# Rescheduling of the per-engine step plans: lookup preparation, first-block table splitting, tile interleaving and the last block's tail

A Trainium2 kernel in raw Bass, reviewed for correctness before it was run.

## The reference

~~~python
import numpy as np
import jax
import jax.numpy as jnp
def _softmax(x, axis=-1):
    return jax.nn.softmax(x, axis=axis)
def _gelu(x):
    return jax.nn.gelu(x, approximate=True)
def _silu(x):
    return jax.nn.silu(x)
def _sigmoid(x):
    return jax.nn.sigmoid(x)
def _layernorm(x, axis=-1, eps=1e-05):
    m = jnp.mean(x, axis=axis, keepdims=True)
    v = jnp.var(x, axis=axis, keepdims=True)
    return (x - m) / jnp.sqrt(v + eps)
def _scatter_add(tgt, idx, src, axis=0):
    return tgt.at[idx].add(src)
def _segment_sum(src, seg, n):
    return jax.ops.segment_sum(src, seg, n)
kernel_name = 'mk_dlrm_tower_d1_rec_r8_c86f00'
def setup_inputs(seed: int=0):
    np.random.seed(seed)
    _w = jnp.asarray
    def _rec_inputs():
        import jax
        import jax.numpy as jnp
        _tk = jax.random.key(seed)
        ids = jnp.stack([jax.random.randint(jax.random.fold_in(_tk, 200 + f), (2048,), 0, v, jnp.int32) for f, v in enumerate([1250, 125000, 1000, 1000, 1250, 12500, 1000, 12500, 1000, 1000, 1000, 12500, 1000, 1250, 1000, 1000, 12500, 12500, 12500, 1250, 1250, 12500, 1250, 12500, 1000, 1000])], axis=1)
        tbl_0 = 0.05 * jax.random.normal(jax.random.fold_in(_tk, 500 + 0), (1250, 128), jnp.float32)
        tbl_1 = 0.05 * jax.random.normal(jax.random.fold_in(_tk, 500 + 1), (125000, 128), jnp.float32)
        tbl_2 = 0.05 * jax.random.normal(jax.random.fold_in(_tk, 500 + 2), (1000, 128), jnp.float32)
        tbl_3 = 0.05 * jax.random.normal(jax.random.fold_in(_tk, 500 + 3), (1000, 128), jnp.float32)
        tbl_4 = 0.05 * jax.random.normal(jax.random.fold_in(_tk, 500 + 4), (1250, 128), jnp.float32)
        tbl_5 = 0.05 * jax.random.normal(jax.random.fold_in(_tk, 500 + 5), (12500, 128), jnp.float32)
        tbl_6 = 0.05 * jax.random.normal(jax.random.fold_in(_tk, 500 + 6), (1000, 128), jnp.float32)
        tbl_7 = 0.05 * jax.random.normal(jax.random.fold_in(_tk, 500 + 7), (12500, 128), jnp.float32)
        tbl_8 = 0.05 * jax.random.normal(jax.random.fold_in(_tk, 500 + 8), (1000, 128), jnp.float32)
        tbl_9 = 0.05 * jax.random.normal(jax.random.fold_in(_tk, 500 + 9), (1000, 128), jnp.float32)
        tbl_10 = 0.05 * jax.random.normal(jax.random.fold_in(_tk, 500 + 10), (1000, 128), jnp.float32)
        tbl_11 = 0.05 * jax.random.normal(jax.random.fold_in(_tk, 500 + 11), (12500, 128), jnp.float32)
        tbl_12 = 0.05 * jax.random.normal(jax.random.fold_in(_tk, 500 + 12), (1000, 128), jnp.float32)
        tbl_13 = 0.05 * jax.random.normal(jax.random.fold_in(_tk, 500 + 13), (1250, 128), jnp.float32)
        tbl_14 = 0.05 * jax.random.normal(jax.random.fold_in(_tk, 500 + 14), (1000, 128), jnp.float32)
        tbl_15 = 0.05 * jax.random.normal(jax.random.fold_in(_tk, 500 + 15), (1000, 128), jnp.float32)
        tbl_16 = 0.05 * jax.random.normal(jax.random.fold_in(_tk, 500 + 16), (12500, 128), jnp.float32)
        tbl_17 = 0.05 * jax.random.normal(jax.random.fold_in(_tk, 500 + 17), (12500, 128), jnp.float32)
        tbl_18 = 0.05 * jax.random.normal(jax.random.fold_in(_tk, 500 + 18), (12500, 128), jnp.float32)
        tbl_19 = 0.05 * jax.random.normal(jax.random.fold_in(_tk, 500 + 19), (1250, 128), jnp.float32)
        tbl_20 = 0.05 * jax.random.normal(jax.random.fold_in(_tk, 500 + 20), (1250, 128), jnp.float32)
        tbl_21 = 0.05 * jax.random.normal(jax.random.fold_in(_tk, 500 + 21), (12500, 128), jnp.float32)
        tbl_22 = 0.05 * jax.random.normal(jax.random.fold_in(_tk, 500 + 22), (1250, 128), jnp.float32)
        tbl_23 = 0.05 * jax.random.normal(jax.random.fold_in(_tk, 500 + 23), (12500, 128), jnp.float32)
        tbl_24 = 0.05 * jax.random.normal(jax.random.fold_in(_tk, 500 + 24), (1000, 128), jnp.float32)
        tbl_25 = 0.05 * jax.random.normal(jax.random.fold_in(_tk, 500 + 25), (1000, 128), jnp.float32)
        _rk = jax.random.fold_in(_tk, 7)
        r_dense_features = -0.000292821 + 1.00034 * jax.random.normal(jax.random.fold_in(_rk, 101), (2048, 128), jnp.float32)
        W_top1 = 0.0405887 * jax.random.normal(jax.random.fold_in(_tk, 801), (607, 512), jnp.float32)
        W_top2 = 0.0441942 * jax.random.normal(jax.random.fold_in(_tk, 802), (512, 256), jnp.float32)
        W_top3 = 0.0625 * jax.random.normal(jax.random.fold_in(_tk, 803), (256, 1), jnp.float32)
        b_top1 = jnp.zeros((512,), jnp.float32)
        b_top2 = jnp.zeros((256,), jnp.float32)
        return (r_dense_features, ids, tbl_0, tbl_1, tbl_2, tbl_3, tbl_4, tbl_5, tbl_6, tbl_7, tbl_8, tbl_9, tbl_10, tbl_11, tbl_12, tbl_13, tbl_14, tbl_15, tbl_16, tbl_17, tbl_18, tbl_19, tbl_20, tbl_21, tbl_22, tbl_23, tbl_24, tbl_25, W_top1, b_top1, W_top2, b_top2, W_top3)
    r_dense_features, ids, tbl_0, tbl_1, tbl_2, tbl_3, tbl_4, tbl_5, tbl_6, tbl_7, tbl_8, tbl_9, tbl_10, tbl_11, tbl_12, tbl_13, tbl_14, tbl_15, tbl_16, tbl_17, tbl_18, tbl_19, tbl_20, tbl_21, tbl_22, tbl_23, tbl_24, tbl_25, W_top1, b_top1, W_top2, b_top2, W_top3 = _rec_inputs()
    def _L0_rec_setup():
        import jax, jax.numpy as jnp
        import numpy as np
        F = 26
        _TRIU_I, _TRIU_J = np.triu_indices(F + 1, k=1)
        key = jax.random.key(seed)
        k1, k2 = jax.random.split(key)
        B, D = (4096, 128)
        dense_features = jax.random.normal(k1, (B, D), dtype=jnp.float32)
        sparse_features = jax.random.normal(k2, (B, F, D), dtype=jnp.float32)
        return {'dense_features': dense_features, 'sparse_features': sparse_features}
    _L0_rec_all = _L0_rec_setup()
    _L0_rec_in = {k: v for k, v in _L0_rec_all.items() if k in ()}
    del _L0_rec_all
    return {'r_dense_features': r_dense_features, 'ids': ids, 'tbl_0': tbl_0, 'tbl_1': tbl_1, 'tbl_2': tbl_2, 'tbl_3': tbl_3, 'tbl_4': tbl_4, 'tbl_5': tbl_5, 'tbl_6': tbl_6, 'tbl_7': tbl_7, 'tbl_8': tbl_8, 'tbl_9': tbl_9, 'tbl_10': tbl_10, 'tbl_11': tbl_11, 'tbl_12': tbl_12, 'tbl_13': tbl_13, 'tbl_14': tbl_14, 'tbl_15': tbl_15, 'tbl_16': tbl_16, 'tbl_17': tbl_17, 'tbl_18': tbl_18, 'tbl_19': tbl_19, 'tbl_20': tbl_20, 'tbl_21': tbl_21, 'tbl_22': tbl_22, 'tbl_23': tbl_23, 'tbl_24': tbl_24, 'tbl_25': tbl_25, 'W_top1': W_top1, 'b_top1': b_top1, 'W_top2': W_top2, 'b_top2': b_top2, 'W_top3': W_top3}
def reference(r_dense_features, ids, tbl_0, tbl_1, tbl_2, tbl_3, tbl_4, tbl_5, tbl_6, tbl_7, tbl_8, tbl_9, tbl_10, tbl_11, tbl_12, tbl_13, tbl_14, tbl_15, tbl_16, tbl_17, tbl_18, tbl_19, tbl_20, tbl_21, tbl_22, tbl_23, tbl_24, tbl_25, W_top1, b_top1, W_top2, b_top2, W_top3):
    import jax
    import jax.numpy as jnp
    def _L0_rec_ref(dense_features, sparse_features):
        import jax, jax.numpy as jnp
        import numpy as np
        F = 26
        _TRIU_I, _TRIU_J = np.triu_indices(F + 1, k=1)
        combined = jnp.concatenate([dense_features[:, None, :], sparse_features], axis=1)
        interactions = jnp.einsum('bfd,bgd->bfg', combined, combined)
        interactions_flat = interactions[:, _TRIU_I, _TRIU_J]
        return jnp.concatenate([dense_features, interactions_flat], axis=1)
    e = jnp.stack([tbl_0[ids[:, 0]], tbl_1[ids[:, 1]], tbl_2[ids[:, 2]], tbl_3[ids[:, 3]], tbl_4[ids[:, 4]], tbl_5[ids[:, 5]], tbl_6[ids[:, 6]], tbl_7[ids[:, 7]], tbl_8[ids[:, 8]], tbl_9[ids[:, 9]], tbl_10[ids[:, 10]], tbl_11[ids[:, 11]], tbl_12[ids[:, 12]], tbl_13[ids[:, 13]], tbl_14[ids[:, 14]], tbl_15[ids[:, 15]], tbl_16[ids[:, 16]], tbl_17[ids[:, 17]], tbl_18[ids[:, 18]], tbl_19[ids[:, 19]], tbl_20[ids[:, 20]], tbl_21[ids[:, 21]], tbl_22[ids[:, 22]], tbl_23[ids[:, 23]], tbl_24[ids[:, 24]], tbl_25[ids[:, 25]]], axis=1)
    z = _L0_rec_ref(r_dense_features, e)
    z = z.reshape(z.shape[0], -1)
    h = jnp.concatenate([z, r_dense_features], axis=1)
    h = jnp.maximum(h @ W_top1 + b_top1, 0.0)
    h = jnp.maximum(h @ W_top2 + b_top2, 0.0)
    y = h @ W_top3
    return y
_drawn_inputs = setup_inputs
def setup_inputs(seed=0):
    import zlib
    import numpy as np
    out = dict(_drawn_inputs(seed))
    spreads = {'b_top1': (0.0, 0.1), 'b_top2': (0.0, 0.1)}
    factors = {}
    for name, (base, spread) in spreads.items():
        noise = np.random.default_rng([zlib.crc32(name.encode()), seed]).standard_normal(out[name].shape)
        drawn = base * np.exp(spread * noise) if base else spread * noise
        out[name] = jnp.asarray(drawn.astype(out[name].dtype))
    for name, factor in factors.items():
        out[name] = (out[name] * factor).astype(out[name].dtype)
    return out
~~~

## The kernel before

This version passed the check below.

~~~python
from contextlib import ExitStack
import concourse.bass as bass
from concourse import mybir
F32 = mybir.dt.float32
F16 = mybir.dt.float16
BF16 = mybir.dt.bfloat16
I32 = mybir.dt.int32
ACT = mybir.ActivationFunctionType
ALU = mybir.AluOpType
P = 128
RESIDENT = (3, 8, 9, 2, 25, 10, 14, 24)
FROM_TILE = {"first": (0, 0, 0, 0, 0, 0, 0, 0), "middle": (0, 0, 0, 0, 1, 4, 4, 4), "last": (0, 0, 0, 4, 4, 4, 4, 4)}
def dlrm_tower(nc, dense, ids, ids_t, tables, w1, b1, w2, b2, w3, out):
    batch, d_emb = dense.shape
    n_tab = len(tables)
    NF = n_tab + 1
    NP = NF * (NF - 1) // 2
    TILES = batch // P
    TPB = 4
    BLOCKS = TILES // TPB
    COLS = TPB * P
    J = 4
    U = P // J
    GP = 32 * (J - 1) + NF
    H1, H2 = w2.shape
    C1, C2 = H1 // P, H2 // P
    ZC = 3
    ZK = NP // ZC
    assert d_emb == P and ZK * ZC == NP and w1.shape[0] == 2 * P + NP
    TQ = 4
    ALWAYS = [r for i, r in enumerate(RESIDENT) if not any(FROM_TILE[share][i] for share in FROM_TILE)]
    N_LOOKUPS = {share: sum(t < TPB for t in FROM_TILE[share]) for share in FROM_TILE}
    NR, NK = len(RESIDENT), N_LOOKUPS["middle"]
    turned = [f for f in range(NF) if f - 1 not in ALWAYS]
    FILLS = []
    for f in turned:
        if FILLS and len(FILLS[-1]) < TQ and FILLS[-1][-1] == f - 1:
            FILLS[-1].append(f)
        else:
            FILLS.append([f])
    T_FILLS = len(FILLS)
    def in_fill(t, k, share):
        return [f for f in FILLS[k] if f - 1 not in RESIDENT or t < FROM_TILE[share][RESIDENT.index(f - 1)]]
    for share in FROM_TILE:
        for fs in [in_fill(t, k, share) for t in range(TPB) for k in range(T_FILLS)]:
            assert fs and fs[-1] - fs[0] == len(fs) - 1
    SLOT = {f: i for i, f in enumerate(turned)}
    GQ = 4
    G_FILLS = U // GQ
    V = tables[RESIDENT[0]].shape[0]
    V_C = -(-V // P)
    V_K = V // V_C
    HALVES = 2
    HC = V_C // HALVES
    assert all(tables[r].shape[0] == V for r in RESIDENT) and V_K * V_C == V and HC * HALVES == V_C
    assert V <= 2048
    A_UNITS = -(-(NF - 1) // TQ)
    UNITS = [("rows", i) for i in range(A_UNITS)] + [("pairs", i) for i in range(ZC)] \
        + [("layer1", i) for i in range(C1)] + [("layer2", i) for i in range(C2)] + [("layer3", 0)]
    NU = len(UNITS)
    ROWS_DONE, PAIRS_DONE, L1_DONE, L2_DONE = A_UNITS, A_UNITS + ZC, A_UNITS + ZC + C1, NU - 1
    W_BANKS = 2
    G_BANKS = 3
    UNIT_ENGINE = ["VS"[i % 2] if k in ("rows", "pairs") else "S" for k, i in UNITS]
    def emptied_by(engine, n):
        return sum(e == engine for e in UNIT_ENGINE[:n])
    def halves(kind, o, count):
        return [(kind, o, h) for h in range(HALVES) if o < count]
    def row_numbers(o, count):
        return [("I", o)] if o < count else []
    def units_of(part):
        return [("W", n, part) for n in range(NU)]
    def body_steps(last=False):
        plan = []
        NK = N_LOOKUPS["last" if last else "middle"]
        for k in range(G_FILLS):
            plan.append(("G", -1, k))
            if k == 2:
                plan += [("I", 0), ("I", 1)] + halves("H", 0, NK)[:1]
            if k == 5:
                plan += halves("H", 0, NK)[1:]
        units = units_of(None)
        per_slot = [2, 2, 1, 2, 2, 1] if last else [2, 2, 1, 2, 0, 2, 1, 1, 0, 1]
        for x in range(HALVES * NK):
            o, h = divmod(x, HALVES)
            if h == 0:
                plan += row_numbers(o + 2, NK)
            plan.append(("O", o, h))
            if o + 1 < NK:
                plan.append(("H", o + 1, h))
            plan += units[:per_slot[x]]
            del units[:per_slot[x]]
        fills = [("T", 0, k) for k in range(T_FILLS)]
        for n in (1, 1, 1, 1, 1, 1) if last else (1, 2, 2, 1):
            plan += fills[:n] + units[:1]
            del fills[:n], units[:1]
        tiles = tile_steps()
        plan += tiles[:1] + [("V", None)] + tiles[1:6] + units
        if not last:
            return plan + tiles[6:]
        units = units_of(0)
        t2, t3 = [[("T", t, k) for k in range(T_FILLS)] for t in (TPB - 2, TPB - 1)]
        g2 = [("G", TPB - 2, k) for k in range(G_FILLS)]
        half_done = tiles.index(g2[0])
        late = t2[3:]
        plan += [step for step in tiles[6:half_done] if step not in late] + [("D", 0)]
        for pattern in "WWtWWtWWtW", "gWgWgWg", "WgWTWgTWTWTgWTvgT", "W":
            for step in pattern:
                plan.append(("V", 0) if step == "v" else {"W": units, "t": late, "T": t3, "g": g2}[step].pop(0))
        return plan + [("D", 1)]
    def tile_steps():
        plan = []
        for t in range(TPB - 1):
            late = G_FILLS - T_FILLS if t == TPB - 2 else 0
            for k in range(G_FILLS):
                if late <= k < T_FILLS + late:
                    plan.append(("T", t + 1, k - late))
                plan.append(("G", t, k))
        return plan + [("D", None)]
    def first_steps():
        plan = [("R", 0, 0), ("I", 0), ("H", 0, 0), ("M", 0, 0), ("R", 0, 1), ("M", 0, 1), ("H", 0, 1)]
        plan += [("I", 1)] + halves("R", 1, NR) + halves("M", 1, NR) + halves("R", 2, NR)
        for o in range(NR):
            for h in range(HALVES):
                plan.append(("O", o, h))
                for kind, ahead in (("H", 1), ("M", 2), ("R", 3)):
                    plan += halves(kind, o + ahead, NR)[h:h + 1]
            plan += row_numbers(o + 2, NR)
            if o >= NR - T_FILLS:
                plan.append(("T", 0, o - (NR - T_FILLS)))
        tiles = tile_steps()
        return plan + tiles[:-8] + [("A",)] + tiles[-8:]
    FIRST, BODY, SPLIT = first_steps(), body_steps(), body_steps(last=True)
    LAST = [("G", -1, k) for k in range(G_FILLS)] + [("P", 0), ("P", 1)] + units_of(1)[:ROWS_DONE] + [("P", 2)] \
        + units_of(1)[ROWS_DONE:PAIRS_DONE] + [("P", 3)] + units_of(1)[PAIRS_DONE:]
    with ExitStack() as ctx:
        def sb(name, shape, dt=F32):
            return ctx.enter_context(nc.sbuf_tensor(name, shape, dt))
        def bank(name):
            return ctx.enter_context(nc.psum_tensor(name, [P, 512], F32))
        def sem(name):
            return ctx.enter_context(nc.semaphore(name))
        idx = sb("idx", [P, TPB, n_tab], I32)
        rows = sb("rows", [P, TPB, len(turned), P])
        emb_t = sb("emb_t", [P, TPB, P, 32])
        dense_t = sb("dense_t", [P, COLS])
        gram = sb("gram", [P, TPB * U, NF])
        h1_pairs = sb("h1_pairs", [P, C1 * COLS])
        pair_rows = h1_pairs[:, 0:J * NP].rearrange("p (j z) -> p j z", j=J)
        h1 = h1_pairs[:].rearrange("p (c n) -> p c n", c=C1)
        h2_pairs = sb("h2_pairs", [P, ZC * COLS])
        pair_cols = h2_pairs[0:ZK, :].rearrange("p (c n) -> p c n", c=ZC)
        h2 = h2_pairs[:, 0:C2 * COLS].rearrange("p (c n) -> p c n", c=C2)
        w1z = sb("w1z", [ZK, ZC, H1])
        w1d = sb("w1d", [P, H1])
        w2s = sb("w2s", [P, C1, H2])
        w3s = sb("w3s", [P, C2])
        b1s = sb("b1s", [P, C1])
        b2s = sb("b2s", [P, C2])
        ones = sb("ones", [P, 1])
        y = sb("y", [1, COLS])
        ident = sb("ident", [P, P])
        parts_sb = sb("parts", [V_K, NR - 2, 3 * V_C * P], BF16)
        parts = [parts_sb[:, r, :] for r in range(NR - 2)] \
            + [x[0:V_K, 0:3 * V_C * P // 2].bitcast(BF16) for x in (h1_pairs, h2_pairs)]
        parts = [x.rearrange("p (i c d) -> p i c d", i=3, c=V_C) for x in parts]
        onehot = sb("onehot", [V_K, HALVES, HC, COLS], BF16)
        ids_row = sb("ids_row", [P, 2, COLS], I32)
        ids_f16 = sb("ids_f16", [P, 2, COLS], F16)
        row_i32 = sb("row_i32", [V_K, V_C], I32)
        row_f32 = sb("row_f32", [V_K, V_C])
        scratch = gram[:].rearrange("p s b -> p (s b)")
        table_in = [scratch[0:V_K, i * V_C * P:(i + 1) * V_C * P] for i in range(2)]
        rest = scratch[0:V_K, 2 * V_C * P:3 * V_C * P]
        w1_second = h1_pairs[:, C1 * COLS - H1:]
        assert 3 * V_C * P // 2 <= min(ZC * COLS, C1 * COLS - H1)
        assert TPB * U * NF >= 3 * V_C * P
        t_bank = [bank(f"t_bank{i}") for i in range(2)]
        g_bank = [bank(f"g_bank{i}") for i in range(G_BANKS)]
        w_bank = [bank(f"w_bank{i}") for i in range(W_BANKS)]
        o_bank = bank("o_bank")
        EARLY_BANKS = t_bank + g_bank[:2]
        FIRST_BANKS = [o_bank, w_bank[0]]
        LAST_BANKS = w_bank + [o_bank]
        idx_loaded = [sem(f"idx_loaded{t}") for t in range(TPB)]
        dense_loaded = [sem(f"dense_loaded{t}") for t in range(TPB)]
        gathered = [[sem(f"gathered{t}_{k}") for k in range(T_FILLS)] for t in range(TPB)]
        rows_free = sem("rows_free")
        weights_loaded = sem("weights_loaded")
        table_loaded = [[sem(f"table_loaded{i}_{h}") for h in range(HALVES)] for i in range(2)]
        high_made = sem("high_made")
        rest_made = sem("rest_made")
        mid_made = sem("mid_made")
        low_made = sem("low_made")
        ids_loaded = [sem(f"ids_loaded{i}") for i in range(2)]
        ids_turned = sem("ids_turned")
        numbers_made = sem("numbers_made")
        row_ready = sem("row_ready")
        onehot_made = sem("onehot_made")
        onehot_used = sem("onehot_used")
        looked_up = sem("looked_up")
        lookup_by_s = sem("lookup_by_s")
        ident_zeroed = sem("ident_zeroed")
        ident_ready = sem("ident_ready")
        pad_zeroed = sem("pad_zeroed")
        w1d_ready = sem("w1d_ready")
        transposed = sem("transposed")
        emb_by_v = sem("emb_by_v")
        emb_by_s = sem("emb_by_s")
        dense_t_ready = sem("dense_t_ready")
        multiplied = sem("multiplied")
        gram_by_v = sem("gram_by_v")
        gram_by_s = sem("gram_by_s")
        unit_filled = sem("unit_filled")
        unit_by_v = sem("unit_by_v")
        unit_by_s = sem("unit_by_s")
        h2_scaled = [sem(f"h2_scaled{c}") for c in range(C2 - 1)]
        h2_weighted = sem("h2_weighted")
        stored = sem("stored")
        NT = TPB * T_FILLS
        NG = TPB * G_FILLS
        assert T_FILLS % 2 == 0 and NG % 2 == 0
        N_WEIGHTS = 7
        dense_tiles = dense.rearrange("(p n) d -> p n d", n=TILES)
        ids_tiles = ids.rearrange("(p n) f -> p n f", n=TILES)
        out_tiles = out.rearrange("(p n) one -> p (n one)", n=TILES)
        def gathers(b, t, k, share):
            first, middle, last = [len([f for f in in_fill(t, k, x) if f > 0]) for x in ("first", "middle", "last")]
            return first + (middle * b if share != "last" else middle * (b - 1) + last)
        def share_of(plan):
            return "first" if plan is FIRST else "last" if plan is SPLIT else "middle"
        def lookups(b, o, first):
            return o if first else NR - NK + NK * b + o
        def rounds_done(b, part):
            return b - 1 if part is None else b
        def groups(part):
            return (0, TPB * U) if part is None else (part * TPB * U // 2, TPB * U // 2)
        def slot_loads(b, o, first):
            if first:
                return o // 2 + 1
            per_block = len(range(o % 2, NK, 2))
            return len(range(o % 2, NR, 2)) - per_block + per_block * b + o // 2 + 1
        def blocks(eng, body):
            body(0, FIRST)
            with eng.Fori(1, BLOCKS - 1) as b:
                body(b, BODY)
            body(BLOCKS - 1, SPLIT)
            body(BLOCKS, LAST)
        def half(x, h):
            return x[:, h * HC * P:(h + 1) * HC * P]
        def load_table(eng, r):
            for h in range(HALVES):
                eng.dma_start(half(table_in[r % 2], h), half(tables[RESIDENT[r]].rearrange("(q c) d -> q (c d)", c=V_C), h)
                              ).then_inc(table_loaded[r % 2][h], 16)
        def part(r, i, h):
            return half(parts[r][:, i].rearrange("p c d -> p (c d)"), h)
        def unit_banks(part):
            return w_bank if part is None else LAST_BANKS
        def unit_bank(n, part):
            kind, i = UNITS[n]
            return EARLY_BANKS[i] if part == 1 and kind == "layer1" else unit_banks(part)[n % len(unit_banks(part))]
        def lookup_bank(o, first):
            return FIRST_BANKS[o % 2] if first else o_bank
        block = ctx.enter_context(nc.Block())
        @block.sync
        def _(sp):
            def load_idx(b, t):
                sp.dma_start(idx[:, t, :], ids_tiles[:, bass.ds(b * TPB + t, 1), :].rearrange("p n f -> p (n f)")
                             ).then_inc(idx_loaded[t], 16)
            def load_dense(b, t):
                sp.dma_start(rows[:, t, 0, :], dense_tiles[:, bass.ds(b * TPB + t, 1), :].rearrange("p n d -> p (n d)")
                             ).then_inc(dense_loaded[t], 16)
            def load_tile(b, t):
                sp.wait_ge(transposed, NT * (b - 1) + T_FILLS * (t + 1))
                load_idx(b, t)
                load_dense(b, t)
            def load_block(b, share):
                load_tile(b, 0)
                load_ids(b, 0)
                load_ids(b, 1)
                for t in range(1, TPB):
                    load_tile(b, t)
                for o in range(2, N_LOOKUPS[share]):
                    load_ids(b, o)
            def load_ids(b, o, first=False):
                if not first or o >= 2:
                    sp.wait_ge(ids_turned, lookups(b, max(o - 1, 0), first))
                row = ids_t[RESIDENT[o]:RESIDENT[o] + 1, bass.ds(COLS * b, COLS)]
                sp.dma_start(ids_row[:, o % 2, :], row.partition_broadcast(P).rearrange("p o n -> p (o n)")
                             ).then_inc(ids_loaded[o % 2], 16)
            load_idx(0, 0)
            load_ids(0, 0, True)
            load_table(sp, 1)
            load_ids(0, 1, True)
            for t in range(1, TPB):
                load_idx(0, t)
            for r in range(2, NR):
                sp.wait_ge(low_made, HALVES * (r - 1))
                load_table(sp, r)
                load_ids(0, r, True)
                if r - 2 < TPB:
                    load_dense(0, r - 2)
            for dst, src in (
                (w1z[:], w1[P:P + NP, :].rearrange("(c p) n -> p c n", p=ZK)),
                (w1d[:], w1[0:P, :]), (w1_second, w1[P + NP:, :]),
                (w2s[:], w2.rearrange("(p c) n -> p c n", c=C1)),
                (w3s[:], w3.rearrange("(p c) one -> p (c one)", c=C2)),
                (b1s[:], b1.rearrange("(p c) -> p c", c=C1)),
                (b2s[:], b2.rearrange("(p c) -> p c", c=C2)),
            ):
                sp.dma_start(dst, src).then_inc(weights_loaded, 16)
            with sp.Fori(1, BLOCKS - 1) as b:
                load_block(b, "middle")
            load_block(BLOCKS - 1, "last")
            sp.wait_ge(stored, 16 * (BLOCKS + 1))
        @block.gpsimd
        def _(pool):
            def gather_block(b, share):
                for t in range(TPB):
                    pool.wait_ge(idx_loaded[t], 16 * (b + 1))
                    for k in range(T_FILLS):
                        if share != "first":
                            pool.wait_ge(transposed, NT * (b - 1) + T_FILLS * t + k + 1)
                            pool.sem_inc(rows_free, 1)
                        for f in in_fill(t, k, share):
                            if f > 0:
                                nc.gpsimd.indirect_dma_start(
                                    rows[:, t, SLOT[f], :], None, tables[f - 1],
                                    bass.IndirectOffsetOnAxis(ap=idx[:, t, f - 1:f], axis=0),
                                ).then_inc(gathered[t][k], 16)
            nc.gpsimd.iota(row_i32[:], pattern=[[1, V_C]], base=0, channel_multiplier=V_C).then_inc(numbers_made, 1)
            nc.gpsimd.memset(ident[:], 0.0).then_inc(ident_zeroed, 1)
            pool.wait_ge(ident_zeroed, 1)
            nc.gpsimd.affine_select(out=ident[:], in_=ident[:], compare_op=ALU.not_equal, fill=1.0,
                                    base=0, pattern=[[-1, P]], channel_multiplier=1).then_inc(ident_ready, 1)
            gather_block(0, "first")
            with pool.Fori(1, BLOCKS - 1) as b:
                gather_block(b, "middle")
            gather_block(BLOCKS - 1, "last")
        @block.tensor
        def _(pe):
            def transposes(b, t, k, share):
                n = T_FILLS * t + k
                if k == 0:
                    pe.wait_ge(dense_loaded[t], 16 * (b + 1))
                pe.wait_ge(gathered[t][k], 16 * gathers(b, t, k, share))
                if n >= 2 or share != "first":
                    pe.wait_ge(emb_by_s if n % 2 else emb_by_v, NT // 2 * b + n // 2)
                for i, f in enumerate(in_fill(t, k, share)):
                    last = nc.tensor.transpose(t_bank[n % 2][:, i * P:(i + 1) * P], rows[:, t, SLOT[f], :], ident[:])
                last.then_inc(transposed, 1)
            def products(b, t, k, share):
                m = G_FILLS * t + k
                if k == 0:
                    n = T_FILLS * (t + 1)
                    pe.wait_ge(emb_by_v, NT // 2 * b + n // 2)
                    pe.wait_ge(emb_by_s, NT // 2 * b + n // 2)
                    if t == 0:
                        pe.wait_ge(lookup_by_s, lookups(b, N_LOOKUPS[share], share == "first"))
                if not (share == "first" and m < 3):
                    ago = 3 if m + G_FILLS >= 3 else 2
                    pe.wait_ge(gram_by_v, NG * b + m - ago + 1)
                    pe.wait_ge(gram_by_s, NG * b + m - ago + 1)
                for i in range(GQ):
                    group = emb_t[:, t % TPB, J * (GQ * k + i):J * (GQ * k + i + 1), :]
                    last = nc.tensor.matmul(g_bank[(m + G_FILLS) % G_BANKS][0:GP, i * J * NF:(i + 1) * J * NF],
                                            group.rearrange("p j f -> p (j f)")[:, 0:GP], group[:, :, 0:NF],
                                            start=True, stop=True)
                last.then_inc(multiplied, 1)
            def select(b, o, h, share):
                first = share == "first"
                to, cols = lookup_bank(o, first), slice(P * FROM_TILE[share][o], COLS)
                if h == 0 and (not first or o > 1):
                    pe.wait_ge(lookup_by_s, lookups(b, o, first) - first)
                if first:
                    pe.wait_ge(low_made, HALVES * o + h + 1)
                pe.wait_ge(onehot_made, HALVES * lookups(b, o, first) + h + 1)
                for c in range(HC):
                    for i in range(3):
                        last = nc.tensor.matmul(to[:, cols], parts[o][:, i, HC * h + c, :], onehot[:, h, c, cols],
                                                start=(h == c == i == 0),
                                                stop=(h == HALVES - 1 and c == HC - 1 and i == 2))
                last.then_inc(looked_up if h == HALVES - 1 else onehot_used, 1)
            def dense_share(i, part, to):
                s0, count = groups(part)
                dense_cols = dense_t[:].rearrange("p (j s) -> p j s", j=J)[:, :, s0:s0 + count]
                nc.tensor.matmul(to[:, 0:J * count], w1d[:, i:H1:C1], dense_cols, start=True, stop=False)
            def unit(b, n, part):
                kind, i = UNITS[n]
                to, banks = unit_bank(n, part), unit_banks(part)
                done = rounds_done(b, part)
                s0, count = groups(part)
                n_cols = J * count
                if n == 0:
                    pe.wait_ge(unit_by_s, emptied_by("S", NU) * done + 1)
                if n >= len(banks):
                    last_fill = n - len(banks)
                    if UNIT_ENGINE[last_fill] == "V":
                        pe.wait_ge(unit_by_v, emptied_by("V", NU) * done + emptied_by("V", last_fill + 1))
                    else:
                        pe.wait_ge(unit_by_s, emptied_by("S", NU) * done + emptied_by("S", last_fill + 1) + 1)
                if kind == "rows":
                    if i == 0:
                        made = NG * b + (NG // 2 if part == 0 else 0)
                        pe.wait_ge(gram_by_v, made)
                        pe.wait_ge(gram_by_s, made)
                    for q, a in enumerate(range(TQ * i, min(TQ * i + TQ, NF - 1))):
                        last = nc.tensor.transpose(to[0:count, q * P:q * P + GP], gram[0:GP, s0:s0 + count, a],
                                                   ident[0:GP, 0:GP])
                elif kind == "pairs":
                    if i == 0:
                        pe.wait_ge(unit_by_v, emptied_by("V", NU) * done + emptied_by("V", ROWS_DONE))
                        pe.wait_ge(unit_by_s, emptied_by("S", NU) * done + emptied_by("S", ROWS_DONE) + 1)
                    for j in range(J):
                        last = nc.tensor.transpose(to[0:ZK, j * count:(j + 1) * count],
                                                   pair_rows[0:count, j, i * ZK:(i + 1) * ZK], ident[0:count, 0:count])
                elif kind == "layer1":
                    cols = slice(i, H1, C1)
                    if part != 1:
                        if i == 0:
                            pe.wait_ge(weights_loaded, 16 * N_WEIGHTS)
                            pe.wait_ge(w1d_ready, 1)
                            pe.wait_ge(dense_t_ready, done + 1)
                        dense_share(i, part, to)
                    if i == 0:
                        pe.wait_ge(unit_by_v, emptied_by("V", NU) * done + emptied_by("V", PAIRS_DONE))
                        pe.wait_ge(unit_by_s, emptied_by("S", NU) * done + emptied_by("S", PAIRS_DONE) + 1)
                    for c in range(ZC):
                        last = nc.tensor.matmul(to[:, 0:n_cols], w1z[:, c, cols], pair_cols[:, c, 0:n_cols],
                                                start=False, stop=(c == ZC - 1))
                elif kind == "layer2":
                    for c in range(C1):
                        if i == 0 and c in (0, C1 - 1):
                            pe.wait_ge(unit_by_s, emptied_by("S", NU) * done + emptied_by("S", L1_DONE) + (c > 0))
                        last = nc.tensor.matmul(to[:, 0:n_cols], w2s[:, c, i:H2:C2], h1[:, c, 0:n_cols],
                                                start=(c == 0), stop=(c == C1 - 1))
                elif part == 1:
                    for c in range(C2):
                        pe.wait_ge(unit_by_s, emptied_by("S", NU) * done + emptied_by("S", L2_DONE) - C2 + c + 2)
                        last = nc.tensor.matmul(to[0:1, 0:n_cols], w3s[:, c:c + 1], h2[:, c, 0:n_cols],
                                                start=(c == 0), stop=(c == C2 - 1))
                else:
                    pe.wait_ge(h2_weighted, done + 1)
                    last = nc.tensor.matmul(to[0:1, 0:n_cols], ones[:], h2[:, 0, 0:n_cols], start=True, stop=True)
                last.then_inc(unit_filled, 1)
            def body(b, plan):
                share = share_of(plan)
                first = share == "first"
                for kind, *at in plan:
                    if kind == "T":
                        transposes(b, *at, share)
                    elif kind == "G":
                        if first and at == [0, 0]:
                            pe.wait_ge(pad_zeroed, 1)
                        products(b, *at, share)
                    elif kind == "O":
                        select(b, *at, share)
                    elif kind == "P":
                        i, = at
                        if i == 0:
                            pe.wait_ge(dense_t_ready, b + 1)
                        dense_share(i, 1, EARLY_BANKS[i])
                    elif kind == "W":
                        unit(b, *at)
            pe.wait_ge(ident_ready, 1)
            blocks(pe, body)
        def empty_tile_bank(eng, b, t, k, share):
            n = T_FILLS * t + k
            fs = in_fill(t, k, share)
            eng.wait_ge(transposed, NT * b + n + 1)
            src = t_bank[n % 2][:, 0:len(fs) * P].rearrange("p (f s) -> p s f", f=len(fs))
            return emb_t[:, t, :, fs[0]:fs[-1] + 1], src
        def gram_part(m, t, k, j):
            q = slice(32 * j, min(32 * j + 32, GP))
            src = g_bank[(m + G_FILLS) % G_BANKS][:, 0:GQ * J * NF].rearrange("p (g j b) -> p g j b", g=GQ, j=J)
            s = U * (t % TPB) + GQ * k
            return gram[q, s:s + GQ, :], src[q, :, j, :]
        def filled_bank(eng, b, n, part):
            eng.wait_ge(unit_filled, NU * rounds_done(b, part) + n + 1)
            return unit_bank(n, part)
        def empty_unit(copy, n, part, src):
            work, i = UNITS[n]
            s0, count = groups(part)
            if work == "pairs":
                return copy(pair_cols[:, i, 0:J * count], src[0:ZK, 0:J * count])
            for q, a in enumerate(range(TQ * i, min(TQ * i + TQ, NF - 1))):
                first_pair = a * NF - a * (a + 1) // 2
                block_a = src[0:count, q * P:(q + 1) * P].rearrange("p (j b) -> p j b", j=J)
                last = copy(pair_rows[0:count, :, first_pair:first_pair + NF - 1 - a], block_a[:, :, a + 1:NF])
            return last
        @block.vector
        def _(dve):
            def cut_rest(r, h):
                dve.wait_ge(high_made, HALVES * r + h + 1)
                if r > 0:
                    dve.wait_ge(low_made, HALVES * (r - 1) + h + 1)
                nc.vector.tensor_tensor(half(rest, h), half(table_in[r % 2], h), part(r, 0, h), ALU.subtract
                                        ).then_inc(rest_made, 1)
            def cut_low(r, h):
                dve.wait_ge(mid_made, HALVES * r + h + 1)
                nc.vector.tensor_tensor(part(r, 2, h), half(rest, h), part(r, 1, h), ALU.subtract
                                        ).then_inc(low_made, 1)
            def one_hot(b, o, h, share):
                first = share == "first"
                if h == 0:
                    dve.wait_ge(ids_turned, lookups(b, o, first) + 1)
                if not first or o > 0:
                    if h < HALVES - 1:
                        dve.wait_ge(onehot_used, lookups(b, o, first))
                    else:
                        dve.wait_ge(looked_up, lookups(b, o, first))
                cols = slice(P * FROM_TILE[share][o], COLS)
                for c in range(HC):
                    at = HC * h + c
                    last = nc.vector.tensor_scalar(onehot[:, h, c, cols], ids_f16[0:V_K, o % 2, cols],
                                                   row_f32[:, at:at + 1], None, ALU.is_equal)
                last.then_inc(onehot_made, 1)
            dve.wait_ge(numbers_made, 1)
            nc.vector.tensor_copy(row_f32[:], row_i32[:]).then_inc(row_ready, 1)
            nc.vector.memset(ones[:], 1.0)
            nc.vector.memset(emb_t[:, :, :, NF:], 0.0).then_inc(pad_zeroed, 1)
            dve.wait_ge(row_ready, 1)
            def body(b, plan):
                share = share_of(plan)
                first = share == "first"
                for kind, *at in plan:
                    if kind == "T":
                        t, k = at
                        if (T_FILLS * t + k) % 2 == 0:
                            if not first and t == k == 0:
                                dve.wait_ge(dense_t_ready, b)
                            dst, src = empty_tile_bank(dve, b, t, k, share)
                            nc.vector.tensor_copy(dst, src).then_inc(emb_by_v, 1)
                    elif kind == "G":
                        t, k = at
                        m = G_FILLS * t + k
                        dve.wait_ge(multiplied, NG * b + m + 1)
                        for j in (0, 1):
                            last = nc.vector.tensor_copy(*gram_part(m, t, k, j))
                        last.then_inc(gram_by_v, 1)
                    elif kind == "R":
                        cut_rest(*at)
                    elif kind == "M":
                        cut_low(*at)
                    elif kind == "H":
                        one_hot(b, *at, share)
                    elif kind == "A":
                        dve.wait_ge(weights_loaded, 16 * N_WEIGHTS)
                        nc.vector.tensor_tensor(w1d[:], w1d[:], w1_second, ALU.add).then_inc(w1d_ready, 1)
                        dve.wait_ge(w1d_ready, 1)
                    elif kind == "V":
                        done = rounds_done(b, at[0])
                        total = h2[:, 0, 0:J * groups(at[0])[1]]
                        for c in range(C2):
                            dve.wait_ge(unit_by_s, emptied_by("S", NU) * done + emptied_by("S", L2_DONE) - C2 + c + 2)
                            if c == 0:
                                nc.vector.tensor_scalar(total, total, w3s[:, 0:1], None, ALU.mult
                                                        ).then_inc(h2_scaled[0], 1)
                            else:
                                dve.wait_ge(h2_scaled[c - 1], done + 1)
                                nc.vector.scalar_tensor_tensor(
                                    out=total, in0=h2[:, c, 0:J * groups(at[0])[1]], scalar=w3s[:, c:c + 1], in1=total,
                                    op0=ALU.mult, op1=ALU.add
                                ).then_inc(h2_scaled[c] if c < C2 - 1 else h2_weighted, 1)
                    elif kind == "W" and UNIT_ENGINE[at[0]] == "V":
                        empty_unit(nc.vector.tensor_copy, *at, filled_bank(dve, b, *at)).then_inc(unit_by_v, 1)
            blocks(dve, body)
        @block.scalar
        def _(act):
            def cut_high(r, h):
                act.wait_ge(table_loaded[r % 2][h], 16 * (r // 2 + 1))
                nc.scalar.copy(part(r, 0, h), half(table_in[r % 2], h)).then_inc(high_made, 1)
            def cut_middle(r, h):
                act.wait_ge(rest_made, HALVES * r + h + 1)
                nc.scalar.copy(part(r, 1, h), half(rest, h)).then_inc(mid_made, 1)
            load_table(act, 0)
            def body(b, plan):
                share = share_of(plan)
                first = share == "first"
                for kind, *at in plan:
                    if kind == "T":
                        t, k = at
                        if (T_FILLS * t + k) % 2 == 1:
                            dst, src = empty_tile_bank(act, b, t, k, share)
                            nc.scalar.copy(dst, src).then_inc(emb_by_s, 1)
                    elif kind == "G":
                        t, k = at
                        m = G_FILLS * t + k
                        act.wait_ge(multiplied, NG * b + m + 1)
                        for j in (2, 3):
                            last = nc.scalar.copy(*gram_part(m, t, k, j))
                        last.then_inc(gram_by_s, 1)
                    elif kind == "I":
                        o, = at
                        act.wait_ge(ids_loaded[o % 2], 16 * slot_loads(b, o, first))
                        if not first or o >= 2:
                            act.wait_ge(onehot_made, HALVES * lookups(b, max(o - 1, 0), first))
                        nc.scalar.copy(ids_f16[:, o % 2, :], ids_row[:, o % 2, :]).then_inc(ids_turned, 1)
                    elif kind == "R":
                        cut_high(*at)
                    elif kind == "M":
                        cut_middle(*at)
                    elif kind == "O" and at[1] == HALVES - 1:
                        o = at[0]
                        act.wait_ge(looked_up, lookups(b, o, first) + 1)
                        t = FROM_TILE[share][o]
                        nc.scalar.copy(emb_t[:, t:, :, RESIDENT[o] + 1],
                                       lookup_bank(o, first)[:, P * t:].rearrange("p (t s) -> p t s", t=TPB - t)
                                       ).then_inc(lookup_by_s, 1)
                    elif kind == "D":
                        part, = at
                        if not first and part != 1:
                            act.wait_ge(stored, 16 * b)
                            act.wait_ge(unit_filled, NU * (b - 1) + L1_DONE)
                        tiles = {None: range(TPB), 0: range(TPB // 2), 1: range(TPB // 2, TPB)}[part]
                        act.wait_ge(emb_by_v, NT // 2 * b + T_FILLS // 2 * tiles[-1] + 1)
                        for t in tiles:
                            last = nc.scalar.copy(
                                dense_t[:].rearrange("p (j t u) -> p t j u", j=J, t=TPB)[:, t],
                                emb_t[:, t, :, 0].rearrange("p (u j) -> p j u", j=J))
                        last.then_inc(dense_t_ready, 1)
                    elif kind == "A":
                        act.wait_ge(weights_loaded, 16 * N_WEIGHTS)
                        nc.scalar.copy(y[:, 0:1], b1s[0:1, 0:1]).then_inc(unit_by_s, 1)
                    elif kind == "W" and UNIT_ENGINE[at[0]] == "S":
                        n, part = at
                        work, i = UNITS[n]
                        src = filled_bank(act, b, n, part)
                        done = rounds_done(b, part)
                        n_cols = J * groups(part)[1]
                        if work == "layer1":
                            last = nc.scalar.activation(h1[:, i, 0:n_cols], src[:, 0:n_cols], ACT.Relu, bias=b1s[:, i:i + 1])
                        elif work == "layer2":
                            last = nc.scalar.activation(h2[:, i, 0:n_cols], src[:, 0:n_cols], ACT.Relu, bias=b2s[:, i:i + 1])
                        elif work != "layer3":
                            last = empty_unit(nc.scalar.copy, n, part, src)
                        else:
                            if part == 1:
                                act.wait_ge(stored, 16 * done)
                            tiles = TPB if part is None else TPB // 2
                            last = nc.scalar.copy(y[:, 0:n_cols].rearrange("o (u j t) -> o j t u", j=J, t=tiles),
                                                  src[0:1, 0:n_cols].rearrange("o (j t u) -> o j t u", j=J, t=tiles))
                        last.then_inc(unit_by_s, 1)
                        if work == "layer3":
                            act.wait_ge(unit_by_s, emptied_by("S", NU) * (done + 1) + 1)
                            start = TPB * (b - 1) if part is None else TPB * (BLOCKS - 1) + part * tiles
                            act.dma_start(out_tiles[:, bass.ds(start, tiles)],
                                          y[:, 0:n_cols].rearrange("o (q t) -> o q t", t=tiles)).then_inc(stored, 16)
            blocks(act, body)
N_TABLES = 26
_INS = ["r_dense_features", "ids"] + [f"tbl_{i}" for i in range(N_TABLES)] + ["W_top1", "b_top1", "W_top2", "b_top2", "W_top3"]
def kernel(**inputs):
    import numpy as _np
    import concourse.bacc as _bacc
    from concourse import mybir as _mybir
    from concourse.bass_utils import run_bass_kernel_spmd as _run
    nc = _bacc.Bacc("TRN2", target_bir_lowering=False, num_devices=1)
    arrays, aps = {}, {}
    for name in _INS:
        a = _np.ascontiguousarray(inputs[name])
        arrays[f"in_{name}"] = a
        aps[name] = nc.dram_tensor(f"in_{name}", a.shape, _mybir.dt.from_np(a.dtype), kind="ExternalInput").ap()
    batch, n_tab = arrays["in_ids"].shape
    a = _np.ascontiguousarray(arrays["in_ids"].reshape(P, batch // P, n_tab).transpose(2, 1, 0).reshape(n_tab, batch))
    arrays["in_ids_t"] = a
    ids_t = nc.dram_tensor("in_ids_t", a.shape, _mybir.dt.from_np(a.dtype), kind="ExternalInput").ap()
    out = nc.dram_tensor("out_y", (batch, 1), F32, kind="ExternalOutput").ap()
    dlrm_tower(nc, aps["r_dense_features"], aps["ids"], ids_t, [aps[f"tbl_{i}"] for i in range(N_TABLES)],
               aps["W_top1"], aps["b_top1"], aps["W_top2"], aps["b_top2"], aps["W_top3"], out)
    r = _run(nc, [arrays], core_ids=[0])
    return r.results[0]["out_y"]
~~~

## The change

The change reorders the shared step plans that TensorE, VectorE and ScalarE walk, without touching the instructions themselves. Row-number and one-hot steps move later among the previous block's gram fills, and the first tile loop issues its transposes one step earlier. The last block's transposes and units interleave differently. In the first block, the high-part cut of the third resident table moves out of the preamble and into the first lookup's slots.

~~~diff
--- before.py
+++ after.py
@@ -74,11 +74,11 @@
         plan = []
         NK = N_LOOKUPS["last" if last else "middle"]
         for k in range(G_FILLS):
             plan.append(("G", -1, k))
-            if k == 2:
+            if k == 3:
                 plan += [("I", 0), ("I", 1)] + halves("H", 0, NK)[:1]
-            if k == 5:
+            if k == 7:
                 plan += halves("H", 0, NK)[1:]
         units = units_of(None)
         per_slot = [2, 2, 1, 2, 2, 1] if last else [2, 2, 1, 2, 0, 2, 1, 1, 0, 1]
         for x in range(HALVES * NK):
@@ -103,28 +103,29 @@
         g2 = [("G", TPB - 2, k) for k in range(G_FILLS)]
         half_done = tiles.index(g2[0])
         late = t2[3:]
         plan += [step for step in tiles[6:half_done] if step not in late] + [("D", 0)]
-        for pattern in "WWtWWtWWtW", "gWgWgWg", "WgWTWgTWTWTgWTvgT", "W":
+        for pattern in "tWWtWtWWWW", "gWgWgWg", "WgWTWgTWTWTgWTvTg", "W":
             for step in pattern:
                 plan.append(("V", 0) if step == "v" else {"W": units, "t": late, "T": t3, "g": g2}[step].pop(0))
         return plan + [("D", 1)]
     def tile_steps():
         plan = []
         for t in range(TPB - 1):
-            late = G_FILLS - T_FILLS if t == TPB - 2 else 0
+            late = {0: -1, TPB - 2: G_FILLS - T_FILLS}.get(t, 0)
+            plan += [("T", t + 1, k) for k in range(-late)]
             for k in range(G_FILLS):
                 if late <= k < T_FILLS + late:
                     plan.append(("T", t + 1, k - late))
                 plan.append(("G", t, k))
         return plan + [("D", None)]
     def first_steps():
         plan = [("R", 0, 0), ("I", 0), ("H", 0, 0), ("M", 0, 0), ("R", 0, 1), ("M", 0, 1), ("H", 0, 1)]
-        plan += [("I", 1)] + halves("R", 1, NR) + halves("M", 1, NR) + halves("R", 2, NR)
+        plan += [("I", 1)] + halves("R", 1, NR) + halves("M", 1, NR)
         for o in range(NR):
             for h in range(HALVES):
                 plan.append(("O", o, h))
-                for kind, ahead in (("H", 1), ("M", 2), ("R", 3)):
+                for kind, ahead in (("H", 1),) + (("R", 2),) * (o == 0) + (("M", 2), ("R", 3)):
                     plan += halves(kind, o + ahead, NR)[h:h + 1]
             plan += row_numbers(o + 2, NR)
             if o >= NR - T_FILLS:
                 plan.append(("T", 0, o - (NR - T_FILLS)))
~~~

## The check

The check is the build for the chip, then a run in the instruction-level simulator with its race detector on. The run must end, and the outputs must be finite and agree with the reference within bounds. The ways it can end:

A. it passes
B. a data race: two accesses to the same memory (SBUF, PSUM or DRAM) that nothing orders, a PSUM bank conflict among them
C. a semaphore race: a wait that different increments can meet, or an increment or clear that is not ordered with a wait and can change what the wait sees
D. deadlock or hang: instructions wait on each other for ever, whether the build finds the cycle, the simulator stops, or the run times out
E. NaN or inf turns up in an output or on the way
F. wrong values: finite, but they differ from the reference by more than the check allows
G. a read of memory that was never written or still holds another tile's data, or an access out of bounds
H. the build refuses the kernel: no space, an operand or instruction that the hardware rules do not allow, or a check of the builder such as low-precision accumulation
I. the chip stops the program with an error

## The review, before the run

TensorE, VectorE and ScalarE walk the same plan, and nearly every wait is a count computed from a step's own indices. A move is therefore safe only if steps of one kind still appear in index order.

**Least trusted: `first_steps`, the R and M steps of o = 0.** The preamble used to hold R(2,0) and R(2,1). Now the loop uses `(("H", 1),) + (("R", 2),) * (o == 0) + (("M", 2), ("R", 3))`, each sliced `[h:h + 1]`. It expands to:
- h=0: O00, H10, R20, M20, R30
- h=1: O01, H11, R21, M21, R31

The R order is now R00, R01, R10, R11, R20, **R30, R21**, R31. The waits still assume that R(r,h) is increment number 2r+h+1.

Real counts of `high_made` (ScalarE) and `rest_made` (VectorE): R20 is 5, R30 is 6, R21 is 7, R31 is 8.

- VectorE R30 waits for `high_made` ≥ 7, which only ScalarE's R21 supplies. ScalarE gets there: O01 needs `looked_up` ≥ 1, and PE's O01 needs only `low_made` ≥ 2 and `onehot_made` ≥ 2. There is no deadlock.
- VectorE then runs `cut_rest(3,0)`, which writes half 0 of `rest` and raises `rest_made` to 6.
- ScalarE M21 executes `act.wait_ge(rest_made, HALVES * r + h + 1)`, that is ≥ 6. R30 satisfies it, although R21 is the seventh increment.
- ScalarE therefore runs `nc.scalar.copy(part(2, 1, 1), half(rest, 1))` while VectorE still has H11 and then `cut_rest(2,1)` to run. That cut writes the same half of `rest`.

Nothing orders this read and write. VectorE's R21 waits for `high_made` ≥ 6 and `low_made` ≥ 4, both met before M21. It does not wait for `mid_made` until `cut_low(2,1)`. ScalarE's read of `rest` half 1 and VectorE's write of it are unordered in both directions.

**What the stale read would do to values.** `rest` half 1 still holds table 1's remainder, so the bytes were written and the read gives no NaN. `cut_low(2,1)` then stores bf16(rest − wrong middle). High + middle + low still rebuilds the table to roughly 2^-18 relative, because the low part absorbs the wrong middle. The output would probably stay within bounds, so the race detector is what should stop the run.

**After R31 the counts line up again.** M30 needs `rest_made` ≥ 7 and M31 needs ≥ 8, both after their own cuts. M steps remain in index order, so PE's `low_made` waits and the table reloads at `low_made` ≥ 2(r−1) hold. `table_in[0]` is reloaded with table 4 only after M21.

**Other moves checked:**
- I0/I1/H00 after G(−1,3) and H01 after G(−1,7): still before O00. Their `onehot_made`, `onehot_used` and `looked_up` waits name only earlier lookups. Safe.
- `tile_steps` for t=0 gives T10, T11, G00, T12, G01 and so on. T fills stay in order n=6,7,8…, each bank waits for fill n−2, and G00 needs only tile 0's three fills per engine. `range(-late)` is empty for late=2. The length stays 43, so the `-8` and `6` slices stay in range.
- V after T10 in the middle body: T12 waits for fill 6, which VectorE empties before V. No cycle.
- Reuse of `emb_t` tile 1: PE order puts G(1,*) of the previous block before the new T(1,*), and T(0,0) waits for `dense_t_ready`. Safe.
- Last block: "tWWtWtWWWW" keeps 7 W and 3 t. The third pattern keeps 6 W, 4 g, 6 T and one v. T(2,3..5) precede G(2,0), and T(3,5) precedes LAST's G(−1,0). `transposed` stays monotone for the gathers and loads.
- `unit_filled`, `unit_by_v`, `unit_by_s`: W order unchanged.
- Each compute semaphore in the fault is incremented by one engine in order, so the wait is miscounted rather than met by competing increments.
- Shapes, dtypes and space are unchanged.

Chances: A 3%, B 91%, C 2%, D 1%, E 0%, F 2%, G 1%, H 0%, I 0%.

Forecast: B.

## The result

The version failed with a data race.

~~~text
RaceCondition: Single-core race (core 0)
READ(gram) without proper synchronization with prior op WRITE(gram) which is DVE instruction #31, but this READ is only synchronized with DVE instructions through #26.
Prior Instruction I-3243 : DVE TensorTensor wait:S[low_made]>=4 out=[dt.float32@gram_set+2560:[[3456, 125], [1, 512]]] in=[dt.float32@gram_set+512:[[3456, 125], [1, 512]], dt.bfloat16@parts_set+6656:[[18432, 125], [1, 512]]] op=AluOpType.subtract  update:S[rest_made]++1
Current Instruction I-4083 : ACT TensorCopy wait:S[rest_made]>=6 out=[dt.bfloat16@parts_set+7680:[[18432, 125], [1, 512]]] in=[dt.float32@gram_set+2560:[[3456, 125], [1, 512]]]  update:S[mid_made]++1
~~~

## The repair

A later version passed the same check. Against the failing version:

~~~diff
--- before.py
+++ after.py
@@ -124,7 +124,7 @@
         for o in range(NR):
             for h in range(HALVES):
                 plan.append(("O", o, h))
-                for kind, ahead in (("H", 1),) + (("R", 2),) * (o == 0) + (("M", 2), ("R", 3)):
+                for kind, ahead in (("R", 2), ("H", 1), ("M", 2)):
                     plan += halves(kind, o + ahead, NR)[h:h + 1]
             plan += row_numbers(o + 2, NR)
             if o >= NR - T_FILLS:
~~~

## Why

The fault is in `first_steps`. The change took `halves("R", 2, NR)` out of the preamble and put the cuts of table 2 into the o = 0 slots with `(("H", 1),) + (("R", 2),) * (o == 0) + (("M", 2), ("R", 3))`. Each kind is sliced `[h:h + 1]`, so h = 0 gives R(2,0), M(2,0), R(3,0), and only h = 1 gives R(2,1), M(2,1), R(3,1). The order of R steps becomes R(2,0), R(3,0), R(2,1), R(3,1).

The waits do not follow the plan. They assume that step (r, h) is increment 2r + h + 1. `cut_middle` waits with `act.wait_ge(rest_made, HALVES * r + h + 1)`, which for (2,1) is 6. The real sixth increment of `rest_made` comes from `cut_rest(3, 0)`, and `cut_rest(2, 1)` supplies the seventh.

The message fits this exactly. With `V_C` = 8 and `HC` = 4, `half(rest, 1)` starts at column 2048 + 512 = 2560 of `gram`. The writer reads `gram_set+512` (half 1 of `table_in[0]`) and `parts_set+6656`, which is 2·3072 + 512: the high part of table 2, half 1. It is therefore `cut_rest(2, 1)`, and its `low_made` wait of 4 agrees. The reader writes `parts_set+7680`, which is 6144 + 1024 + 512: the middle part of table 2, half 1. It is therefore `cut_middle(2, 1)`, waiting for `S[rest_made]>=6`.

Counting VectorE instructions from one also agrees:

- three set-up instructions, 1 to 3
- R(0,0) 4, the first one-hot 5 to 8, M(0,0) 9, R(0,1) 10, M(0,1) 11, the next one-hot 12 to 15
- R(1,0) 16, R(1,1) 17, M(1,0) 18, M(1,1) 19
- one-hot (1,0) 20 to 23, R(2,0) 24, M(2,0) 25, R(3,0) 26
- one-hot (1,1) 27 to 30, R(2,1) 31

The read is synchronised through #26, which is R(3,0), and the conflicting write is #31, which is R(2,1).

The `high_made` order is swapped too, but that does no harm. VectorE's R(3,0) waits for 7, which ScalarE reaches only with its own R(2,1). When VectorE comes to its R(2,1), the high part it reads is already made.

The repair changes the tuple to `(("R", 2), ("H", 1), ("M", 2))` for every o. Both halves of table o + 2 are then cut inside slot o, before any half of table o + 3. R(2,1) is again the sixth increment, and the unchanged wait means what it says. This cures the ordering; it does not merely quiet the detector. Dropping `("R", 3)` and using one lead for all o is what does it. Placing R ahead of H is not needed for the count.

The rest of the failing change (the later `k == 3` and `k == 7`, the `late` table in `tile_steps`, the new patterns of the last block) is untouched by the repair. It passed with the repaired version, so it has nothing to do with the fault.

The evidence does not settle whether the simulated read saw old or new bytes. The message lists the write as the prior operation but shows only that no order is enforced. No comparison with the reference is shown for the failing version.

## On a chip

Harm is possible, because nothing in the code orders ScalarE's read of `rest` half 1 against VectorE's write of it, so the middle part can be cut from table 1's remainder. A wrong middle alone is mostly absorbed by `cut_low`. But an early `mid_made` also lets `cut_low(2, 1)` follow `cut_rest(2, 1)` with no effective wait, and the Trainium skill's page "VectorE: DVE Perf Modes" reports measured stale reads between consecutive Vector instructions with no semaphore between them; how large the output error would be was not run.

## The review in hindsight

The review was right and named the exact pair. The deciding step was listing the new R order, "R00, R01, R10, R11, R20, **R30, R21**, R31", and setting real increment numbers against the wait of 6 in `cut_middle`. The tool's #26 and #31 are the two steps it named.

There is one flaw, in the remark on values: "High + middle + low still rebuilds the table to roughly 2^-18 relative, because the low part absorbs the wrong middle." That assumes `cut_low(2, 1)` reads the fresh `rest`. In the correct order its `mid_made` wait also proves that `cut_rest(2, 1)` has finished. Here M21 on ScalarE can complete before VectorE's R21, so that proof is gone, and the two VectorE steps stand next to each other in the plan. This did not affect the forecast.

## What to carry to other kernels

When a wait value is computed from a step's own indices, check that the plan still issues the steps of that kind in index order. After any reordering, expand the plan and number the increments of each semaphore. Slicing several look-ahead distances per half can interleave two items even when each item's own steps stay in order. A count met by the wrong step can also remove whatever that wait proved for later steps, including instructions on the same engine.
